# A change to a kernel

A Trainium2 kernel in raw Bass. Each change is traced through the code before it is run; then its result is given, and at the end why.

## The inputs

The reference program's inputs, by name, type and shape:

~~~text
x: float32 [6250, 128]
src: int32 [200000]
dst: int32 [200000]
edge_type_2: int32 [200000]
edge_type_64: int32 [200000]
edge_weight: float32 [200000]
L0_gnn_W_self: float32 [128, 128]
L0_gnn_b_self: float32 [128]
L0_gnn_W_msg: float32 [128, 128]
L0_gnn_b_msg: float32 [128]
L0_gnn_rel_emb: float32 [64, 128]
L1_gnn_W0: float32 [128, 128]
L1_gnn_b0: float32 [128]
L1_gnn_W1: float32 [128, 128]
L1_gnn_b1: float32 [128]
L1_gnn_attention: float32 [2, 4, 32]
L1_gnn_scale: float32 [2, 4, 32]
L1_gnn_offset: float32 [2, 4, 32]
L2_gnn_W_data: float32 [128, 128]
L2_gnn_b_data: float32 [128]
L2_gnn_W_control: float32 [128, 128]
L2_gnn_b_control: float32 [128]
L2_gnn_W_self: float32 [128, 128]
L2_gnn_b_self: float32 [128]
L3_gnn_W: float32 [128, 128]
L3_gnn_b: float32 [128]
~~~

## The kernel

This version passes the check below. Parts that the changes do not touch are left out, as marked.

~~~python
import concourse.bass as bass
from concourse import mybir
from contextlib import ExitStack
from collections import namedtuple
P = 128
ALU = mybir.AluOpType
ACT = mybir.ActivationFunctionType
AX = mybir.AxisListType
F32 = mybir.dt.float32
F32R = mybir.dt.float32r
BF16 = mybir.dt.bfloat16
I32 = mybir.dt.int32
# ... lines 13 to 15 left out
QUAD = 4
# ... lines 17 to 24 left out
NTE = 50
# ... lines 26 to 28 left out
def gnn_four_layers_kernel(nc, t, out):
# ... lines 30 to 34 left out
    NT = -(-N // P)
# ... lines 36 to 52 left out
    with ExitStack() as ctx:
        def sb(name, shape, dt, c=ctx):
            return c.enter_context(nc.sbuf_tensor(name, shape, dt))
        def sem(name, c=ctx):
            return c.enter_context(nc.semaphore(name))
        def ps(name, shape, c, dt=F32):
            return c.enter_context(nc.psum_tensor(name, shape, dt))
# ... lines 60 to 81 left out
        ident_f = sb("ident_f", [P, P], F32)
# ... lines 83 to 88 left out
        B = sb("B", [P, NT, P], F32)
        terms_at = nc.sbuf_base
        SUMS_BYTES = -(-NT * XW * 4 // 32) * 32
        ROW = 2 * P + 2
        terms = sb("terms", [P, (SUMS_BYTES + NT * ROW * 4) // 2], BF16)
        X = terms[:, 0:NT * 3 * P].rearrange("p (t s d) -> p t s d", s=3, d=P)
# ... lines 95 to 105 left out
        with ExitStack() as c1:
# ... lines 107 to 109 left out
            iota_1 = sb("iota_1", [P, 16], BF16, c1)
            tri_b = sb("tri_b", [P, P], BF16, c1)
            ones_b = sb("ones_b", [P, P], BF16, c1)
            ones_f = sb("ones_f", [P, P], F32, c1)
            zero_b = sb("zero_b", [P, P], BF16, c1)
            beyond = sb("beyond", [P, TOP * NX], BF16, c1)
            shut = sb("shut", [P, 1], F32, c1)
            second = sb("second", [P, 2, DIG // 2, 7, DIG, 2], BF16, c1)
            V = sb("V", [P, 3, 32 * 10, 2], BF16, c1)
            O = sb("O", [P, 2, 512], BF16, c1)
            R = sb("R", [P, 2, 512], BF16, c1)
            M = sb("M", [P, 512], BF16, c1)
            rank = sb("rank", [P, 2, 32], F32, c1)
            place = sb("place", [P, 2, 32, 2], BF16, c1)
            VO = sb("VO", [P, 2, 32 * 8 * DIG], BF16, c1)
            PM = sb("PM", [P, 2, 32, P], BF16, c1)
            ety64 = PM[:, :, :, :].rearrange("p h n w -> p (h n w)")[:, 0:2 * COLS].bitcast(I32)
            out_hot = sb("out_hot", [P, 2, 16, NTE + P + 2], BF16, c1)
            dego = sb("dego", [NT, P], F32, c1)
            degs = sb("degs", [P, NT], F32, c1)
            valid = sb("valid", [P, 2], F32, c1)
            total_of = sb("total_of", [P, 1], F32, c1)
            junk = out_hot[:, :, :, :].rearrange("p h n w -> p (h n w)")
            WT = sb("WT0", [P, 2, P], F32, c1)
            wnat = sb("wnat0", [P, 3, P], F32, c1)
            relT = sb("relT0", [P, REL], F32, c1)
            bias = sb("bias0", [P, 2, P], F32, c1)
            rel_r = sb("rel_r0", [REL, P], F32, c1)
            xT = sb("xT0", [P, P], F32, c1)
            msg = sb("msg0", [P, P], F32, c1)
# ... lines 140 to 153 stand in the diff
                if level == 2 and d == ND1 - 1:
                    w = 4
                if level == 3:
                    for j in range(min(TOP, NT - TOP * d)):
                        if j * NT // (2 * DIG) == part:
                            w, extra = 16, (TOP * d + j, j * NT // DIG % 2, j * NT % DIG)
                npos, ngrp, nf = ((8, 4, 8), (DIG, 2, 7), (DIG, 2, 6))[level - 1]
                return Unit(level, d, part, npos, ngrp, nf, w, extra)
            units = [unit_of(1, 0, n) for n in range(COLS // 32)]
            A_N = len(units)
            ready = {}
            for d in range(ND1 + 1):
                if d < ND1:
                    units += [unit_of(2, d, r) for r in range(DIG // 2)]
                    ready[d] = len(units)
                if d > 0:
                    units += [unit_of(3, d - 1, r) for r in range(DIG // 2 if d < ND1 else 2)]
# ... lines 171 to 177 stand in the diff
                i, sub = divmod(n - LIN_AT, 3)
                return (i, sub) if 0 <= i < NT else (None, None)
            def fields_of(n):
                u = units[n]
                held = u.nf + (2 if u.level == 1 else 1)
                return V[:, n % 3, 0:u.npos * u.ngrp * held, :].rearrange("p (f c) b -> p f c b", f=held)
            with nc.Block() as block:
# ... lines 185 to 188 left out
                def load_edges(eng, tl, name, done):
                    for a, b in by_sixteens(full):
                        eng.dma_start(tl[a:b, 0:COLS], t[name][a * COLS:b * COLS].rearrange("(p c) -> p c", c=COLS)).then_inc(done, 16)
                    if rest:
                        eng.dma_start(tl[full:full + 1, 0:rest], t[name][full * COLS:E].rearrange("(p c) -> p c", p=1)).then_inc(done, 16)
                @block.sync
                def _(sp):
                    sp.wait_ge(pads, 5)
                    for tl, name, done in ((esrc, "src", ends[0]), (edst, "dst", ends[1])):
                        load_edges(sp, tl, name, done)
# ... lines 199 to 201 left out
                    for j, w in enumerate(("L0_gnn_b_msg", "L0_gnn_b_self")):
                        sp.dma_start(bias[:, j, :], t[w].rearrange("(a n) -> a n", a=1).broadcast_to([P, P])).then_inc(s_load, 16)
                    sp.wait_ge(fields, FIELDS)
                    sp.wait_ge(prep, PREP)
                    sp.dma_start(edges_d.rearrange("(p c) f -> p (c f)", p=P), terms[:, 0:COLS * NF]).then_inc(s_stored, 16)
# ... lines 207 to 209 left out
                    for a, b in by_sixteens(last):
                        sp.dma_start(B[a:b, :, :], t["x"][a * NT:b * NT, :].rearrange("(p t) d -> p t d", t=NT)).then_inc(s_xin, 16)
                    sp.dma_start(B[last:P, 0:N - last * NT, :], t["x"][last * NT:N, :].rearrange("(p t) d -> p t d", p=P - last)).then_inc(s_xin, 16)
                @block.gpsimd
                def _(gp):
# ... lines 215 to 228 left out
                    gp.memset(ident_f[:, :], 0.0).then_inc(tri_made, 1)
                    gp.wait_ge(tri_made, 2)
                    gp.affine_select(out=ident_f[:, :], in_=ident_f[:, :], compare_op=ALU.not_equal, fill=1.0,
                                     base=0, pattern=[[-1, P]], channel_multiplier=1).then_inc(consts, 1)
                    gp.wait_ge(consts, 6)
                    gp.memset(B[96:P, N - (P - 1) * NT:NT, :], 0.0).then_inc(s_pad, 1)
                    gp.wait_ge(s_pad, 1)
                    gp.memset(ones_f[:, :], 1.0).then_inc(consts, 1)
# ... lines 237 to 242 left out
                    for d in range(ND1):
# ... lines 244 to 246 left out
                        gp.wait_ge(s_kind, 3 * d)
                        gp.tensor_scalar(high, kind, float(REL), -float(REL), ALU.is_ge, ALU.mult).then_inc(s_kind, 1)
                        gp.wait_ge(s_kind, 3 * d + 1)
                        gp.tensor_tensor(rel_p[:, a:b, :], twice(kind, b - a), twice(high, b - a), ALU.add).then_inc(s_kind, 1)
                        gp.wait_ge(s_kind, 3 * d + 2)
                        gp.tensor_scalar(kind, high, -1.0 / REL, None, ALU.mult).then_inc(s_kind, 1)
                    gp.wait_ge(s_kind, 3 * ND1)
                @block.scalar
                def _(act):
# ... lines 256 to 261 left out
                    act.activation(edges[:, :, F_SL], psrc, ACT.Copy, bias=1.0).then_inc(fields, 1)
                    act.activation(edges[:, :, F_TS], esrc, ACT.Copy).then_inc(fields, 1)
                    act.wait_ge(prep, 6)
                    act.activation(edges[:, :, F_DL], pdst, ACT.Copy, bias=1.0).then_inc(fields, 1)
                    act.activation(edges[:, :, F_TD], edst, ACT.Copy).then_inc(fields, 1)
                    act.wait_ge(prep, 11)
                    act.activation(edges[:, :, F_D1], psrc, ACT.Copy, bias=1.0).then_inc(fields, 1)
                    act.activation(edges[:, :, F_D2], pdst, ACT.Copy, bias=1.0).then_inc(fields, 1)
                    act.activation(edges[:, :, F_D3], edst, ACT.Copy, bias=1.0).then_inc(fields, 1)
                    def double(n):
                        u = units[n]
                        cols = u.npos * u.ngrp
                        if n >= 3:
                            act.wait_ge(s_val, n - 2)
                            act.wait_ge(s_outhot, 2 * min(n - 2, A_N))
                        if u.level == 1:
                            act.activation(fields_of(n), edges[:, u.part * 32:(u.part + 1) * 32, 0:10].rearrange("p c f -> p f c").unsqueeze(3).broadcast_to([P, 10, 32, 2]), ACT.Copy).then_inc(s_dup, 1)
                        elif u.level == 2:
                            act.wait_ge(s_ev, A_N)
                            held = first[:, u.d, :, :].rearrange("p f (a g) -> p (f a) g", g=DIG)[:, :, 2 * u.part:2 * u.part + 2]
                            act.activation(V[:, n % 3, 0:cols * 8, :].rearrange("p (a g) b -> p a g b", g=2), held.unsqueeze(3).broadcast_to([P, 8 * DIG, 2, 2]), ACT.Copy).then_inc(s_dup, 1)
                        else:
                            act.wait_ge(s_ev, ready[u.d])
                            held = second[:, u.d % 2, u.part, :, :, :].rearrange("p f a g -> p (f a g)")
                            act.activation(V[:, n % 3, 0:cols * 7, :], twice(held, cols * 7), ACT.Copy).then_inc(s_dup, 1)
                    def looked(n):
# ... lines 288 to 292 left out
                        act.activation(R[:, n % 2, 0:k], pR[n % 2][:, 0:k], ACT.Copy).then_inc(s_look, 1)
                    def paired(n):
# ... lines 295 to 299 left out
                        act.activation(place[:, n % 2, 0:cols, :], twice(rank[:, n % 2, 0:cols], cols), ACT.Copy).then_inc(s_pair, 1)
                    def evict(n):
# ... lines 302 to 304 left out
                        if u.level == 1:
                            there = first[:, :, :, 4 * u.part:4 * u.part + 4]
                            act.activation(there, got[:, :, 0:ND1, :].rearrange("p g b f -> p b f g"), ACT.Copy).then_inc(s_ev, 1)
                        elif u.level == 2:
                            if u.d >= 2:
                                act.wait_ge(s_dup, done_with[u.d - 2])
                            for g in range(2):
                                there = second[:, u.d % 2, 0:u.w // 2, :, 2 * u.part + g, :]
                                ins = act.activation(there, got[:, g, :, :].rearrange("p (a b) f -> p a f b", b=2), ACT.Copy)
                            ins.then_inc(s_ev, 1)
                        else:
                            for g in range(2):
# ... lines 317 to 323 left out
                                for col, k, at in pieces:
                                    part = got[:, g, at:at + k, :]
                                    act.activation(recs_v[:, col:col + k, :, 0:2], part[:, :, 0:2].unsqueeze(3).broadcast_to([P, k, 2, 2]), ACT.Copy, bias=-1.0)
                                    ins = act.activation(recs_v[:, col:col + k, :, 2:4].rearrange("p c k x -> p c x k"), part[:, :, 2:6].rearrange("p c (x k) -> p c x k", k=2), ACT.Copy)
                            ins.then_inc(s_ev, 1)
                    def weights_turned():
                        act.wait_ge(turned, 3)
                        act.activation(WT[:, :, :].rearrange("p w n -> p (w n)"), pW[:, 0:2 * P], ACT.Copy).then_inc(wt_made, 1)
                        act.activation(relT[:, :], pW[:, 2 * P:2 * P + REL], ACT.Copy).then_inc(wt_made, 1)
                    act.wait_ge(prep, PREP)
                    act.wait_ge(fields, FIELDS)
                    for a, b in phases:
# ... lines 336 to 338 left out
                        for n in range(a, b):
                            paired(n)
                            if n > a:
                                evict(n - 1)
                            if n + 1 < b:
                                looked(n + 1)
                            i, sub = slot_of(n)
                            if sub == 1:
# ... lines 347 to 353 stand in the diff
                                weights_turned()
                            if n == A_N + 20 + 14:
                                act.wait_ge(s_deg, 4)
                                act.activation(degs[:, :], degs[:, :], ACT.Sqrt).then_inc(s_deg, 1)
                        evict(b - 1)
                @block.tensor
                def _(pe):
                    def count(n):
# ... lines 362 to 367 left out
                        pe.matmul(pR[n % 2][:, 0:k], tri_b[:, :], O[:, n % 2, 0:k], start=True, stop=False, skip_group_check=True)
                        for j in range(u.npos - 1):
                            m = u.npos - 1 - j
                            mm = pe.matmul(pR[n % 2][:, (j + 1) * row:k].rearrange("p (m r) -> p m r", r=row), ones_b[:, :],
                                           O[:, n % 2, j * row:(j + 1) * row].unsqueeze(1).broadcast_to([P, m, row]), start=False, stop=m == 1, skip_group_check=True)
                        mm.then_inc(s_cnt, 1)
                    def route(n):
# ... lines 375 to 381 left out
                        for g in range(u.ngrp):
                            for j in range(u.npos):
                                col = j * u.ngrp + g
                                mm = pe.matmul(pV[n % 2][:, g * row:(g + 1) * row].rearrange("p (f b) -> p f b", f=u.nf), PM[:, n % 2, col, :], values[:, :, col, :],
                                               start=j == 0, stop=j == u.npos - 1, skip_group_check=True)
                        mm.then_inc(s_out, 1)
                    def sources(n):
                        for h in range(2):
                            pe.wait_ge(s_outhot, 2 * n + h + 1)
                            for k in range(16):
                                mm = pe.matmul(pD[0:NT, 0:P], out_hot[:, h, k, 0:NT], out_hot[:, h, k, NTE + 1:NTE + 1 + P], start=n + h + k == 0,
                                               stop=n == A_N - 1 and h == 1 and k == 15, skip_group_check=True)
                            mm.then_inc(s_outadd, 1)
                    pe.wait_ge(consts, 11)
                    for a, b in phases:
                        count(a)
                        for n in range(a, b):
                            if n + 1 < b:
                                count(n + 1)
                            if n == A_N - 10:
                                pe.wait_ge(s_load, 16 * 5)
                                for w in range(2):
                                    pe.transpose(pW[:, w * P:(w + 1) * P], wnat[:, w, :], ident_f[:, :]).then_inc(turned, 1)
                                pe.transpose(pW[:, 2 * P:2 * P + REL], wnat[0:REL, 2, :], ident_f[0:REL, 0:REL]).then_inc(turned, 1)
                            if n == A_N + 4:
                                pe.wait_ge(wt_made, 2)
                                pe.matmul(pW[0:REL, 0:P], relT[:, :], WT[:, 0, :], start=True, stop=True).then_inc(s_wt, 1)
                            i, sub = slot_of(n)
# ... lines 410 to 422 stand in the diff
                                pe.transpose(pW[:, P:P + NT], dego[:, :], ident_f[0:NT, 0:NT]).then_inc(s_deg, 1)
                            route(n)
                            if n < A_N:
                                sources(n)
                    pe.wait_ge(s_valid, 2)
                    for k in range(2):
                        mm = pe.matmul(pD[:, 0:1], ones_f[:, :], valid[:, k:k + 1], start=k == 0, stop=k == 1)
                    mm.then_inc(s_total, 1)
                @block.vector
                def _(v):
# ... lines 433 to 453 left out
                    v.tensor_scalar(pdst, pdst, DIG_SHIFT, None, ALU.logical_shift_right).then_inc(s_link, 1)
                    v.wait_ge(s_link, 1)
# ... lines 456 to 458 left out
                    link(v.tensor_tensor(ew, ew, edges[:, :, F_W], ALU.subtract))
                    link(v.tensor_copy(edges[:, :, F_W + 1], ew))
                    v.tensor_tensor(edges[:, :, F_W + 2], ew, edges[:, :, F_W + 1], ALU.subtract).then_inc(prep, 1)
                    v.tensor_scalar(ety2, ety2, 0.0, float(REL), ALU.not_equal, ALU.mult).then_inc(s_link, 1)
                    v.tensor_scalar(ety64, ety64, 0.0, float(REL - 1), ALU.max, ALU.min).then_inc(s_link, 1)
                    v.wait_ge(s_link, 3)
# ... lines 465 to 467 left out
                    v.memset(relx[:, :, :], 0.0).then_inc(s_link, 1)
# ... lines 469 to 478 left out
                    def ranks(n):
# ... lines 480 to 484 left out
                        ins = v.tensor_reduce(rank[:, n % 2, 0:cols], M[:, 0:cols * u.w].rearrange("p (n a) -> p n a", a=u.w), AX.X, ALU.add)
# ... lines 486 to 491 left out
                        o = O[:, n % 2, 0:cols * u.w].rearrange("p (a g w) -> p a g w", g=2, w=u.w)[:, :, g, :]
                        r = rank[:, n % 2, 0:cols].rearrange("p (a g) -> p a g", g=2)[:, :, g]
                        v.wait_ge(s_more, mores[0] - 1)
                        v.scalar_tensor_tensor(out=o[:, :, DIG], in0=r, scalar=float(P), in1=o[:, :, b], op0=ALU.is_ge, op1=ALU.mult).then_inc(s_more, 1)
                        v.wait_ge(s_more, mores[0])
                        v.scalar_tensor_tensor(out=r, in0=o[:, :, DIG], scalar=-float(P), in1=r, op0=ALU.mult, op1=ALU.add).then_inc(s_rank, 1)
                        v.tensor_tensor(o[:, :, b], o[:, :, b], o[:, :, DIG], ALU.subtract).then_inc(s_more, 1)
# ... lines 499 to 531 stand in the diff
                            v.tensor_copy(dego[:, :], pD[0:NT, 0:P]).then_inc(s_deg, 1)
                        if n == A_N + 20 + 11:
                            v.wait_ge(s_deg, 2)
                            v.tensor_scalar(degs[:, :], pW[:, P:P + NT], 1.0, None, ALU.add).then_inc(s_deg, 2)
                        if n == A_N + 20 + 18:
                            v.wait_ge(s_deg, 5)
                            v.reciprocal(deg_out[:, :], degs[:, :]).then_inc(s_deg, 1)
                    def relations(n):
                        steps = (lambda: v.tensor_copy(relw[:, 0:P], pW[0:REL, 0:P]),
                                 lambda: v.tensor_copy(relx[0:REL, 0, :], pW[0:REL, 0:P]),
                                 lambda: v.tensor_tensor(rel_r[:, :], pW[0:REL, 0:P], relx[0:REL, 0, :], ALU.subtract),
                                 lambda: v.tensor_copy(relx[0:REL, 1, :], rel_r[:, :]),
                                 lambda: v.tensor_tensor(relx[0:REL, 2, :], rel_r[:, :], relx[0:REL, 1, :], ALU.subtract))
                        k = n - (A_N + 8)
                        if 0 <= k < len(steps):
                            if k == 0:
                                v.wait_ge(s_wt, 1)
                            v.wait_ge(s_link, 4 + k)
                            steps[k]().then_inc(s_link, 1)
                    def counted(k, a, b):
                        v.scalar_tensor_tensor(out=junk[:, 0:b - a], in0=recs_v[:, a:b, 1, 0], scalar=0.0, in1=one_b[:, 0:1].broadcast_to([P, b - a]),
                                               op0=ALU.is_ge, op1=ALU.mult, accum_out=valid[:, k:k + 1]).then_inc(s_valid, 1)
                    def sources(n):
                        for h in range(2):
                            if n >= 1:
                                v.wait_ge(s_outadd, 2 * n + h - 1)
# ... lines 558 to 560 left out
                            ins.then_inc(s_outhot, 1)
                    mores = [0]
                    for a, b in phases:
                        hot(a)
                        for n in range(a, b):
                            u = units[n]
                            cols = u.npos * u.ngrp
                            v.wait_ge(s_look, n + 1)
                            if n >= 1:
                                v.wait_ge(s_rank, n)
                            v.tensor_tensor(M[:, 0:cols * u.w], O[:, n % 2, 0:cols * u.w], R[:, n % 2, 0:cols * u.w], ALU.mult).then_inc(s_mul, 1)
# ... lines 572 to 578 stand in the diff
                                v.wait_ge(s_out, n - 1)
                            if u.extra is not None:
                                v.wait_ge(s_more, mores[0])
                            pairs = fields_of(n)[:, 0:u.nf, :, :]
                            where = O[:, n % 2, 0:cols * u.w].rearrange("p (n a b) -> p n a b", b=2, a=u.w // 2)
# ... lines 584 to 594 stand in the diff
                                v.wait_ge(s_ev, done_with[ND1 - 3])
                                counted(0, 0, (ND1 - 2) * TOP * NX)
                    v.wait_ge(s_ev, UN)
                    v.wait_ge(s_valid, 1)
                    counted(1, (ND1 - 2) * TOP * NX, RC)
                    v.wait_ge(s_total, 1)
                    v.tensor_scalar(total_of[:, :], pD[:, 0:1], float(SLOTS) - 0.5, None, ALU.is_lt).then_inc(s_total, 1)
                    v.wait_ge(s_total, 2)
                    v.tensor_scalar(shut[:, :], total_of[:, :], -4096.0, None, ALU.mult).then_inc(s_total, 1)
                    v.tensor_scalar(n_over[:, :], total_of[0:1, :], float(E), None, ALU.mult)
                    v.wait_ge(s_total, 3)
                    v.tensor_scalar(iota_own[:, :], iota_b[:, :], shut[:, 0:1], None, ALU.subtract)
        A = sb("A", [P, NT, XW], F32)
# ... lines 608 to 650 left out
        def aggregate_shared(mode, name, acc):
# ... lines 652 to 656 left out
            with ExitStack() as c:
# ... lines 658 to 661 left out
                pC = [ps(f"pC{name}{i}", [P, PAIR, wide], c) for i in range(2)]
                pO = [ps(f"pO{name}{i}", [P, PAIR, 2 * P], c) for i in range(2)]
# ... lines 664 to 672 left out
                with nc.Block() as block:
# ... lines 674 to 678 left out
                    def _(v):
# ... lines 680 to 735 left out
                        def add(o, j):
                            for par in range(2):
# ... lines 738 to 740 left out
                                for k in range(PAIR):
                                    v.wait_ge(s_acc, (g + 2) * PAIR + k)
                                    dst = acc[:, bass.ds(bs[k], 1), 0:width].rearrange("p a w -> p (a w)")
                                    ins = v.tensor_tensor(dst, dst, pO[par][:, k, 0:width], ALU.add)
                                    if mode == "typed":
# ... lines 746 to 748 left out
                                        ins = v.tensor_tensor(number, number, pC[par][:, k, 0:1], ALU.add)
# ... lines 750 to 771 left out
                    def _(act):
                        act.sem_inc(s_cs, DEPTH)
                        def evacuate(g, par):
                            act.wait_ge(s_c, g + 3)
                            act.wait_ge(s_o, g + 1)
                            act.activation(Cs[:, par, :, :], pC[par][:, :, :], ACT.Copy).then_inc(s_cs, 1)
# ... lines 778 to 795 left out
                    def _(pe):
                        pe.sem_inc(s_c, DEPTH)
                        pe.sem_inc(s_o, DEPTH)
                        def table(g, par):
# ... lines 800 to 803 left out
                            for k in range(PAIR):
                                if by_source:
                                    mm = pe.matmul(pC[par][:, k, 0:P], h1[:, par, k, 0:P], h2[:, par, k, :], start=True, stop=True)
                                    if mode == "relation":
                                        mm = pe.matmul(pC[par][:, k, P:2 * P], h3[:, par, k, :], h2[:, par, k, :], start=True, stop=True)
                                    else:
                                        mm = pe.matmul(pC[par][:, k, P:2 * P], h1[:, par, k, P:2 * P], h2[:, par, k, :], start=True, stop=True)
                                else:
                                    mm = pe.matmul(pC[par][:, k, :], h2[:, par, k, :], h1[:, par, k, :], start=True, stop=True)
                            mm.then_inc(s_c, 1)
                        count = pe.value_load(n_over[0:1, 0:1], min_val=0, max_val=MOST)
                        def block_of_chunks(o):
                            pe.wait_ge(s_codes, o * CONV + CONV)
                            apart(pe)
                            with pe.Fori(0, NJ) as j:
                                i = o * NJ + j
                                with pe.If(i * (2 * PAIR) < count):
                                    table(2 * i, 0)
                                    table(2 * i + 1, 1)
                                    for par in range(2):
# ... lines 824 to 827 left out
                                        for k in range(PAIR):
# ... lines 829 to 831 left out
                                            if mode == "weighted":
                                                mm = pe.matmul(o_k, Cs[:, par, k, :], A[:, bass.ds(As[k], 1), :].rearrange("p a w -> p (a w)"), start=True, stop=True)
                                            elif mode == "typed":
                                                for h in range(2):
                                                    for s in range(2):
                                                        mm = pe.matmul(pO[par][:, k, h * P:(h + 1) * P], Cs[:, par, k, h * P:(h + 1) * P],
                                                                       Xr[:, bass.ds(As[k], 1), s * P:(s + 1) * P].rearrange("p a w -> p (a w)"), start=(s == 0), stop=(s == 1))
                                                mm = pe.matmul(pC[par][:, k, 0:2], Cs[:, par, k, P:2 * P], Xr[:, 0, 2 * P:ROW], start=True, stop=True)
                                            elif mode == "plain":
                                                for s in range(2):
                                                    mm = pe.matmul(o_k, Cs[:, par, k, 0:P], Xr[:, bass.ds(As[k], 1), s * P:(s + 1) * P].rearrange("p a w -> p (a w)"),
                                                                   start=(s == 0), stop=(s == 1))
                                            else:
                                                for s in range(3):
                                                    mm = pe.matmul(o_k, Cs[:, par, k, 0:P], X[:, bass.ds(As[k], 1), s, :].rearrange("p a w -> p (a w)"),
                                                                   start=(s == 0), stop=(s == 2 and not by_source))
                                                if mode == "relation":
                                                    for s in range(3):
                                                        mm = pe.matmul(o_k, Cs[:, par, k, P:2 * P], relx[:, s, :], start=False, stop=(s == 2))
                                        mm.then_inc(s_o, 1)
# ... lines 852 to 857 left out
        def aggregate_own(mode, name, acc, k):
# ... lines 859 to 867 left out
            NHB = 4 if mode == "relation" else 2
            AHEAD = 3 if mode == "relation" else 2
            nW, nB, nV = len(WEIGHTS[k]), len(BIASES[k]), len(VECTORS[k])
            with ExitStack() as c:
# ... lines 872 to 901 left out
                WT = sb(f"nWT{name}", [P, nW, P], F32, c) if nW else None
# ... lines 903 to 912 left out
                xT = sb(f"nxT{name}", [P, QUAD, P], F32, c) if nW else None
                wnat = xT[:, 0:nW, :] if nW else None
# ... lines 915 to 921 left out
                pC = [ps(f"qC{name}{i}", [P, 8, P], c) for i in range(2)]
                if mode == "relation":
                    pO = [ps(f"qO{name}{i}", [P, 512], c) for i in range(2)]
                    pE = ps(f"qE{name}", [P, 512], c)
                elif mode == "typed":
                    pO = [ps(f"qO{name}{i}", [P, 512], c) for i in range(2)]
                    pA = ps(f"qA{name}", [P, 2 * P], c)
                else:
                    pO = [ps(f"qO{name}{i}", [P, 512], c) for i in range(2)]
                pN = ps(f"qN{name}", [P, QUAD, P], c)
# ... lines 932 to 937 left out
                SUMS = len(pO)
                s_rel, s_relt, s_reln, s_relm = [sem(f"{n}{name}", c) if mode == "relation" else None for n in ("t_rel", "t_relt", "t_reln", "t_relm")]
                s_total = sem(f"t_total{name}", c) if mode != "weighted" else None
# ... lines 941 to 952 left out
                s_bare, s_wt = [sem(f"{n}{name}", c) if k == 2 else None for n in ("t_bare", "t_wt")]
# ... lines 954 to 980 left out
                with nc.Block() as block:
                    @block.sync
                    def _(sp):
# ... lines 984 to 1005 left out
                        if k == 4:
# ... lines 1007 to 1009 left out
                            for m in range(NB):
                                lo, hi = m * G7, (m + 1) * G7
                                sp.wait_ge(s_new, m + 1)
                                for a, b in by_sixteens(last):
                                    sp.dma_start(out[a * NT:b * NT, :].rearrange("(p t) d -> p t d", t=NT)[:, lo:hi, :], B[a:b, lo:hi, :]).then_inc(s_out, 16)
# ... lines 1015 to 1037 left out
                    def _(v):
# ... lines 1039 to 1047 left out
                        def make(i, q):
# ... lines 1049 to 1058 left out
                            if mode == "weighted":
# ... lines 1060 to 1065 left out
                                ins = v.tensor_tensor(h1[:, par, 0:n, :, :].rearrange("p n s (a b) -> p n s a b", b=2),
# ... lines 1067 to 1096 left out
                        def take(i):
# ... lines 1098 to 1101 left out
                            else:
# ... lines 1103 to 1112 left out
                                ins = v.tensor_tensor(dst, dst, total[:, 0, :], ALU.add)
                                if mode == "typed":
                                    ins = v.tensor_tensor(A1[:, tile_of(i), 0:P], A1[:, tile_of(i), 0:P], total[:, 1, :], ALU.add)
# ... lines 1116 to 1157 left out
                        def node(m, tl, q):
                            n = [DONE[tl, q]]
                            def step(ins):
# ... lines 1161 to 1293 left out
                            if k == 3:
# ... lines 1295 to 1302 left out
                                if at == (0, 5):
                                    after()
                                    for j in range(G7):
                                        ins = v.scalar_tensor_tensor(out=sqr[:, j, :], in0=vec[:, 1, :], scalar=A1[:, m * G7 + j, P:P + 1], in1=sqr[:, j, :],
# ... lines 1307 to 1389 left out
                    def _(act):
# ... lines 1391 to 1481 left out
                        def batch(o, m):
                            for tl, i in turns(o):
                                for u in range(U):
                                    n = cut[u + 1] - cut[u]
                                    if mode == "typed":
                                        G = i * U + u
# ... lines 1488 to 1523 left out
                    def _(pe):
                        pe.sem_inc(s_c, PRE)
                        pe.sem_inc(s_o, PRE)
                        def table(i, u):
                            G = i * U + u
# ... lines 1529 to 1531 left out
                            for j in range(cut[q + 1] - cut[q]):
                                if mode == "weighted":
                                    for s in range(3):
                                        mm = pe.matmul(pC[u % 2][:, j, :], bare[G % 3][:, j, 0, :], h1[:, q % NHB, j, s, :], start=s == 0, stop=s == 2)
# ... lines 1536 to 1538 left out
                                mm = pe.matmul(pC[u % 2][:, j, :], lhsT, rhs, start=True, stop=True)
                            mm.then_inc(s_c, 1)
                        def weights():
                            if nW:
# ... lines 1543 to 1545 left out
                                for j in range(nW):
                                    mm = pe.transpose(pN[:, j, :], wnat[:, j, :], ident_f[:, :])
                                mm.then_inc(s_written, 1)
                        def node(m, tl, q):
                            def turn(use, hf, source=None):
                                lo, hi = HALVES[hf]
                                pe.wait_ge(s_read, pn(m, use))
                                for j in range(lo, hi):
                                    mm = pe.transpose(pN[:, j - lo, :], W1[:, j, :] if source is None else source[:, m * G7 + j, 0:P], ident_f[:, :])
                                mm.then_inc(s_written, 1)
                            def project(use, hf, w, row=None):
# ... lines 1557 to 1561 left out
                                for j in range(hi - lo):
                                    mm = pe.matmul(pN[:, j, :], xT[:, j, :], WT[:, w, :], start=row is None, stop=row is None or j == hi - lo - 1, skip_group_check=True)
# ... lines 1564 to 1597 left out
                        def batch(o, m):
                            for tl, i in turns(o):
                                for u in range(U):
# ... lines 1601 to 1617 left out
                                    if mode == "typed":
                                        if q > 0:
                                            mm = whole(i, q)
# ... lines 1621 to 1623 left out
                                    for j in range(n):
# ... lines 1625 to 1632 left out
                                        if mode == "relation":
                                            mm = pe.matmul(pO[i % SUMS][:, 0:width], table_j, x, start=False, stop=last, skip_group_check=True)
                                        else:
                                            mm = pe.matmul(pO[i % SUMS][:, 0:width], table_j, x, start=first, stop=last)
                                    if mode == "typed" and q == 0:
                                        if i > 0:
                                            pe.wait_ge(s_halved, i)
                                        mm = whole(i, q)
# ... lines 1641 to 1645 left out
                        def whole(i, q):
                            pe.wait_ge(s_kept, i * NQ + q + 1)
                            for a in range(cut[q], cut[q + 1]):
                                mm = pe.matmul(pA[:, :], kept_r[:, q % 2, a - cut[q], :], Xr[:, a, 0:2 * P], start=a == 0, stop=a == NT - 1)
# ... lines 1650 to 1739 left out
~~~

## The check

Each version is built for the chip and then run in the instruction-level simulator with its race detector on. The run must end, and the outputs must be finite and agree with the reference within bounds. A version can fail by a data race, a semaphore race, a deadlock, NaN or inf, wrong values, a read of memory that it has not written, or a refusal by the build. The simulator fills memory that was never written with NaN and refuses most reads of bytes that still belong to an earlier tile.

## Change 1, to the kernel above

~~~diff
--- before.py
+++ after.py
@@ -140,14 +140,15 @@
             pR = [ps(f"pR{i}", [P, 512], c1) for i in range(2)]
             pV = [ps(f"pV{i}", [P, 512], c1) for i in range(2)]
             pD = ps("pD", [P, 512], c1)
-            pL = ps("pL", [P, 3, P], c1)
+            pL = ps("pL", [P, P], c1)
+            pX = ps("pX", [P, 2, P], c1)
             pW = ps("pW", [P, 512], c1)
             names = ("loads", "pads", "consts", "tri_made", "prep", "fields", "s_pad0", "s_load0", "s_xin0", "s_stored", "turned", "wt_made",
                      "s_dup", "s_hot", "s_cnt", "s_look", "s_mul", "s_rank", "s_more", "s_pair", "s_val", "s_perm", "s_out", "s_ev",
-                     "s_outhot", "s_outadd", "s_deg", "s_tp0", "s_xt0", "s_y0", "s_lin0", "s_link0", "s_wt0", "s_valid", "s_total", "s_kind")
+                     "s_outhot", "s_outadd", "s_deg", "s_tp0", "s_xt0", "s_y0", "s_lin0", "s_round0", "s_link0", "s_wt0", "s_valid", "s_total", "s_kind")
             (loads, pads, consts, tri_made, prep, fields, s_pad, s_load, s_xin, s_stored, turned, wt_made,
              s_dup, s_hot, s_cnt, s_look, s_mul, s_rank, s_more, s_pair, s_val, s_perm, s_out, s_ev,
-             s_outhot, s_outadd, s_deg, s_tp, s_xt, s_y, s_lin, s_link, s_wt, s_valid, s_total, s_kind) = [sem(n, c1) for n in names]
+             s_outhot, s_outadd, s_deg, s_tp, s_xt, s_y, s_lin, s_round, s_link, s_wt, s_valid, s_total, s_kind) = [sem(n, c1) for n in names]
             ends = [sem(f"ends{i}", c1) for i in range(2)]
             def unit_of(level, d, part):
                 w, extra = DIG, None
@@ -171,7 +172,7 @@
             UN = len(units)
             phases = [(0, A_N), (A_N, UN)]
             done_with = {u.d: n + 1 for n, u in enumerate(units) if u.level == 3}
-            LIN, LIN_AT = 7, A_N + 28
+            LIN, ROUND, LIN_AT = 3, 2, A_N + 28
             assert LIN_AT + 3 * NT + 1 <= UN
             PREP, FIELDS = 16, 7
             def slot_of(n):
@@ -347,7 +348,16 @@
                                 act.wait_ge(s_tp, i + 1)
                                 if i >= 1:
                                     act.wait_ge(s_y, i)
-                                act.activation(xT[:, :], pL[:, 0, :], ACT.Copy).then_inc(s_xt, 1)
+                                act.activation(xT[:, :], pX[:, 0, :], ACT.Copy).then_inc(s_xt, 1)
+                            if sub == 2:
+                                act.wait_ge(s_y, i + 1)
+                                if i == 0:
+                                    act.wait_ge(s_stored, 16)
+                                act.activation(X[:, i, 0, :], pL[:, :], ACT.Copy).then_inc(s_round, 1)
+                            if sub == 0 and i >= 1 or n == LIN_AT + 3 * NT:
+                                done = (n - LIN_AT) // 3 - 1
+                                act.wait_ge(s_lin, done * LIN + 2)
+                                act.activation(X[:, done, 1, :], msg[:, :], ACT.Copy).then_inc(s_round, 1)
                             if n + 2 < b:
                                 double(n + 2)
                             if n == A_N - 8:
@@ -410,13 +420,14 @@
                             if sub == 0:
                                 pe.wait_ge(s_xin, XIN)
                                 pe.wait_ge(s_xt, i)
-                                pe.transpose(pL[:, 0, :], B[:, i, :], ident_f[:, :]).then_inc(s_tp, 1)
+                                pe.transpose(pX[:, 0, :], B[:, i, :], ident_f[:, :]).then_inc(s_tp, 1)
                             if sub == 1:
                                 pe.wait_ge(s_xt, i + 1)
                                 if i >= 1:
                                     pe.wait_ge(s_lin, (i - 1) * LIN + 2)
-                                for w in range(2):
-                                    mm = pe.matmul(pL[:, 1 + w, :], xT[:, :], WT[:, w, :], start=True, stop=True)
+                                for w, y in ((0, pL[:, :]), (1, pX[:, 1, :])):
+                                    pe.matmul(y, ones_f[0:1, :], bias[0:1, w, :], start=True, stop=False)
+                                    mm = pe.matmul(y, xT[:, :], WT[:, w, :], start=False, stop=True)
                                 mm.then_inc(s_y, 1)
                             if n == A_N + 20 + 8:
                                 pe.wait_ge(s_deg, 1)
@@ -499,33 +510,18 @@
                         mores[0] += 1
                     def linear(n, step):
                         i, sub = slot_of(n)
-                        after_last = sub == 0 and i >= 1 or (n == LIN_AT + 3 * NT)
-                        if step == 0 and after_last:
-                            i = (n - LIN_AT) // 3 - 1
-                            v.wait_ge(s_lin, i * LIN + 6)
-                            v.tensor_tensor(X[:, i, 2, :], msg[:, :], X[:, i, 1, :], ALU.subtract).then_inc(s_lin, 1)
-                            return
-                        if sub != 2:
-                            return
-                        own_x = B[:, i, :]
-                        if step == 0:
+                        if sub == 0 and i >= 1 or n == LIN_AT + 3 * NT:
+                            done = (n - LIN_AT) // 3 - 1
+                            if step == 0:
+                                v.wait_ge(s_round, done * ROUND + 1)
+                                v.wait_ge(s_lin, done * LIN + 1)
+                                v.tensor_tensor(msg[:, :], pL[:, :], X[:, done, 0, :], ALU.subtract).then_inc(s_lin, 1)
+                            if step == 3:
+                                v.wait_ge(s_round, done * ROUND + 2)
+                                v.tensor_tensor(X[:, done, 2, :], msg[:, :], X[:, done, 1, :], ALU.subtract).then_inc(s_lin, 1)
+                        if sub == 2 and step == 2:
                             v.wait_ge(s_y, i + 1)
-                            if i >= 1:
-                                v.wait_ge(s_lin, i * LIN)
-                            v.tensor_tensor(msg[:, :], pL[:, 1, :], bias[:, 0, :], ALU.add).then_inc(s_lin, 1)
-                            v.tensor_tensor(own_x, own_x, pL[:, 2, :], ALU.add).then_inc(s_lin, 1)
-                        if step == 1:
-                            if i == 0:
-                                v.wait_ge(s_stored, 16)
-                            v.wait_ge(s_lin, i * LIN + 2)
-                            v.tensor_scalar(X[:, i, 0, :], msg[:, :], 1.0, None, ALU.mult).then_inc(s_lin, 1)
-                        if step == 2:
-                            v.wait_ge(s_lin, i * LIN + 3)
-                            v.tensor_tensor(msg[:, :], msg[:, :], X[:, i, 0, :], ALU.subtract).then_inc(s_lin, 1)
-                            v.tensor_tensor(own_x, own_x, bias[:, 1, :], ALU.add).then_inc(s_lin, 1)
-                        if step == 3:
-                            v.wait_ge(s_lin, i * LIN + 5)
-                            v.tensor_scalar(X[:, i, 1, :], msg[:, :], 1.0, None, ALU.mult).then_inc(s_lin, 1)
+                            v.tensor_tensor(B[:, i, :], B[:, i, :], pX[:, 1, :], ALU.add).then_inc(s_lin, 1)
                     def degrees(n):
                         if n == A_N + 20 + 4:
                             v.wait_ge(s_outadd, 2 * A_N)
@@ -572,7 +568,6 @@
                             linear(n, 0)
                             if n + 1 < b:
                                 hot(n + 1)
-                            linear(n, 1)
                             ranks(n)
                             linear(n, 2)
                             if n >= 2:
@@ -584,11 +579,11 @@
                             v.tensor_tensor(VO[:, n % 2, 0:cols * u.nf * u.w].rearrange("p (f n a b) -> p f n a b", b=2, a=u.w // 2, f=u.nf),
                                             where.unsqueeze(1).broadcast_to([P, u.nf, cols, u.w // 2, 2]),
                                             pairs.unsqueeze(3).broadcast_to([P, u.nf, cols, u.w // 2, 2]), ALU.mult).then_inc(s_val, 1)
-                            linear(n, 3)
                             degrees(n)
                             relations(n)
                             v.wait_ge(s_pair, n + 1)
                             equal(v, PM[:, n % 2, 0:cols, :], place[:, n % 2, 0:cols, :], cols, P).then_inc(s_perm, 1)
+                            linear(n, 3)
                             if n < A_N:
                                 sources(n)
                             if n == done_with[ND1 - 3] + 3:
~~~

### Trace

1. The diff, hunk by hunk.
 - PSUM: `pL` shrinks from [P,3,P] to [P,P] (512 B per partition), and a new `pX` [P,2,P] takes 1024 B. A semaphore `s_round` is added to both lists at the same position, after `s_lin`.
 - Constants: `LIN` goes from 7 to 3, and `ROUND` is 2.
 - ACT: `xT` is read from `pX[:,0]`. New copies write `X[:,i,0]` from `pL` at sub 2, and `X[:,done,1]` from `msg` at the next sub 0 or at n = LIN_AT+3·NT.
 - PE: the transpose writes `pX[:,0]`. Bias enters as a one-row matmul, and the outputs are `pL` and `pX[:,1]`.
 - DVE: `linear` is rewritten, step 1 is dropped, and step 3 moves behind the `PM` write.

2. PSUM space. `pR` takes two banks, `pV` two, `pD` one, `pL` one, `pX` one and `pW` one: 8 banks of 2 KiB when each tensor has its own. In `aggregate_own`, relation mode holds two `pC` of 4096 B (4 banks), two `pO`, `pE` and `pN`, which is also 8, so nothing outside the scope can occupy PSUM there. It fits.

3. Counts on `s_lin`. Tile i: the `B` add at sub 2 step 2 makes 3i+1, the `msg` subtract at the next n step 0 makes 3i+2, and the `X[:,done,2]` subtract at step 3 makes 3i+3. All come from DVE in that order. The waits are `done*LIN+1`, `done*LIN+2` and PE's `(i-1)*LIN+2`. For tile 0 the values are 1, 2, 3; for tile 5 they are 16, 17, 18; for NT-1 the end is 3·NT. They agree.

4. Counts on `s_round`. ACT makes 2i+1 at sub 2 and 2i+2 at the following sub 0. DVE waits for `done*ROUND+1` and `+2`. One engine increments, in order, so no other increment can meet either wait.

5. Edge trips. At n = LIN_AT, i = 0, and `sub == 0 and i >= 1` is false on both engines. At LIN_AT+3, done = 0. At LIN_AT+3·NT, `slot_of` gives None, the second clause holds and done = NT-1. The assertion `LIN_AT + 3 * NT + 1 <= UN` keeps that trip inside phase two. Negative slots return None.

6. Can PE overwrite `pL` too soon? Tile i's group at sub 1 waits for `s_lin >= (i-1)*3+2`, so DVE's read of `pL` for tile i-1 has ended. That DVE instruction waited for `s_round` 2(i-1)+1, so ACT's read has ended too. The same count covers DVE's earlier read of `pX[:,1]`. Both readers are closed off.

7. Can the transpose of tile i+1 meet DVE's read of `pX[:,1]` in the same bank? Beside `s_xin`, the transpose waits only for `s_xt >= i+1`, which ACT gave before that read. PE, however, has already run `route(n-1)`, which consumes `PM`, and in DVE's iteration n-1 `linear(n, 2)` precedes the `equal(...)` that increments `s_perm`. `count(n + 1)`, consuming `hot(n+1)`, also stands before the transpose. The waits inside those two functions are in left-out lines, but both consume DVE products written after the read. The printed order places the read first.

8. Can ACT and DVE meet in one bank at sub 2? After `s_y` reaches i+1, ACT reads `pL` and DVE reads `pX[:,1]`, perhaps together. The Trainium skill's PSUM page says two engines on one bank and quadrant collide even as readers. They are separate tensors; only packing both into one bank would make them collide, and no printed line shows such packing. Within `pL`, DVE waits for ACT's `s_round`. Within `pX`, ACT's next read of slot 0 follows the next transpose, hence step 7. This remains the riskiest point.

9. Accumulation bits. For each y, `start=True` on the bias row clears the bank's bits and overwrites 128 columns on all quadrants; the second matmul adds. The group on `pL` stops before the one on `pX` starts. The start on `pX` clears bits over slot 0 as well, but slot 0 data is already in `xT` (`s_xt >= i+1`), and clearing leaves data alone.

10. New operands. `ones_f[0:1,:]` is [1,128] fp32 and `bias[0:1,w,:]` is [1,128] fp32, so K=1, M=128, N=128. `ones_f` is written by GpSimd with an increment on `consts`, and PE waits for 11. `bias` is loaded on `s_load`; PE waits for 16·5 at n = A_N-10, well before LIN_AT = A_N+28, and three weights plus two biases make five loads. Every partition of the result receives bias[n], as the broadcast add gave.

11. `msg` reuse. DVE's write for tile i waits for `s_round` 2i+1, which follows ACT's read of the previous `msg`; `s_lin` 3i+1 follows DVE's own previous read. ACT reads after 3i+2. DVE's step 3 rereads `msg` after `s_round` 2i+2, which depends on ACT having seen 3i+2, so the same-engine hazard is closed too.

12. `X` overlays `terms`. The removed DVE wait `s_stored >= 16` now stands on ACT before tile 0's first write. DVE's first `X` write follows `s_round`, so it inherits that order. ACT's own earlier `edges` reads for level 1 precede it on that queue, and ACT's later `s_val` waits in `double` cover them.

13. `B[:, i, :]` is added to only after `s_y >= i+1`, which follows PE's transpose and thus `s_xin`. Both removed bias additions are now in PSUM.

14. Deadlock? At sub 0, DVE step 0 needs ACT's sub 2 copy from iteration n-1, after `looked(n)`, needing `s_y` from PE iteration n-2. ACT's `msg` copy needs DVE step 0, which precedes `ranks(n)`, already needed by `paired(n)`. DVE step 3 needs that copy, after `looked(n+1)`, needing `count(n+1)` and thus `hot(n+1)`, issued before. `evict(n-1)` needs `route(n-1)`, whose `PM` is already made. No circle appears; placing step 3 behind `PM` does not withhold `route(n)`.

15. Arithmetic: y0 = bf16(y), msg = y - y0, then the second and third terms, as before. Only summation order with bias changes, within fp32 rounding. Each DVE subtract has one PSUM input at most.

16. Forecast: a pass. The riskiest access is ACT's `pL` read beside DVE's `pX[:,1]` read, closed by `pX = ps("pX", ...)` being a tensor of its own with eight banks in use; the remaining doubt is bank placement.

Verdict before the run: it passes the check (chance of passing: 83 in 100).

### Result

The version passed the check. It also gave the right result on a Trainium2 chip.

## Why change 1 passed

A near version failed with a data race:

~~~text
PsumBankConflict: PSUM bank conflict (core 0): Activation READ(pL) and the earlier DVE READ(pL) both use PSUM bank 5, partitions 0-31, and nothing orders them: the earlier instruction is DVE instruction #644 and engine Activation is only synchronized with DVE instructions through #643.
Prior Instruction I-17801 : DVE TensorTensor wait:S[s_y0]>=1 out=[dt.float32@B_set:[[6272, 128], [1, 128]]] in=[dt.float32@B_set:[[6272, 128], [1, 128]], dt.float32@pL_set+256:[[384, 128], [1, 128]]] op=AluOpType.add  update:S[s_lin0]++1
[cut]
~~~

From that version to this one (the hunks that bear on the fault; 2 others are left out):

~~~diff
--- before.py
+++ after.py
@@ -141,5 +141,6 @@
             pV = [ps(f"pV{i}", [P, 512], c1) for i in range(2)]
             pD = ps("pD", [P, 512], c1)
-            pL = ps("pL", [P, 3, P], c1)
+            pL = ps("pL", [P, P], c1)
+            pX = ps("pX", [P, 2, P], c1)
             pW = ps("pW", [P, 512], c1)
             names = ("loads", "pads", "consts", "tri_made", "prep", "fields", "s_pad0", "s_load0", "s_xin0", "s_stored", "turned", "wt_made",
@@ -348,10 +349,10 @@
                                 if i >= 1:
                                     act.wait_ge(s_y, i)
-                                act.activation(xT[:, :], pL[:, 0, :], ACT.Copy).then_inc(s_xt, 1)
+                                act.activation(xT[:, :], pX[:, 0, :], ACT.Copy).then_inc(s_xt, 1)
                             if sub == 2:
                                 act.wait_ge(s_y, i + 1)
                                 if i == 0:
                                     act.wait_ge(s_stored, 16)
-                                act.activation(X[:, i, 0, :], pL[:, 1, :], ACT.Copy).then_inc(s_round, 1)
+                                act.activation(X[:, i, 0, :], pL[:, :], ACT.Copy).then_inc(s_round, 1)
                             if sub == 0 and i >= 1 or n == LIN_AT + 3 * NT:
                                 done = (n - LIN_AT) // 3 - 1
@@ -521,5 +522,5 @@
                         if sub == 2 and step == 2:
                             v.wait_ge(s_y, i + 1)
-                            v.tensor_tensor(B[:, i, :], B[:, i, :], pL[:, 2, :], ALU.add).then_inc(s_lin, 1)
+                            v.tensor_tensor(B[:, i, :], B[:, i, :], pX[:, 1, :], ALU.add).then_inc(s_lin, 1)
                     def degrees(n):
                         if n == A_N + 20 + 4:
~~~

The riskiest place is sub 2. Once `s_y` reaches i+1, ACT copies y to `X[:, i, 0, :]` while DVE adds the second product to `B[:, i, :]`, with no wait between them.

In the near version both results lay in `pL`, 3·128·4 = 1536 bytes of one bank. The message names DVE's read at `pL_set+256`, that is `pL[:, 2, :]`, after `S[s_y0]>=1`, so tile 0. The part of it shown does not print the ACT instruction; likely it is the copy from `pL[:, 1, :]` at sub 2. ACT has by then met `ranks(n)`, which just precedes `linear(n, 2)`, and this fits "only synchronized with DVE instructions through #643".

The deciding rule is the message's: two engines in one bank and the same partitions need an order. The Trainium skill's PSUM page agrees, reads against reads included.

Here `pX = ps("pX", [P, 2, P], c1)` moves DVE's operand to another tensor, and the passing run shows that the pair no longer conflicts. Inside `pL`, DVE's subtract waits for `s_round`. Inside `pX`, the next transpose follows `route(n)` of the previous trip, whose `PM` DVE makes after the add.

The trace in hindsight. The forecast was right. Step 8 decided it: it found the unordered ACT and DVE reads and cited the rule that reads collide too. 

Step 8 left bank placement open: 512 and 1024 bytes would fit one 2 KiB bank, and no printed line shows the allocator's choice. The pass settles that for the simulator, and the right result on the chip agrees with it. Step 7 rested on left-out waits in `count` and `route`; step 10 inferred five loads partly from left-out lines. The near version on a chip: not run.

To carry over. When work on one PSUM tensor is split between ACT and DVE after a shared semaphore, check whether both operands lie in one bank, since two reads of disjoint columns also need an order.
